# A change to a kernel

A Trainium2 kernel in Tile for eight cores. Each change is traced through the code before it is run; then its result is given, and at the end why.

## The inputs

From the reference program:

~~~python
kernel_name = 'mk_seq_preln_d1_jaxref_r8_28afbf'
~~~

The reference program's inputs, by name, type and shape, before any split over the cores:

~~~text
L0_attn_x: bfloat16 [8, 1024, 128]
L0_attn_w_wave: bfloat16 [128, 24]
L0_attn_b_wave: bfloat16 [24]
L0_attn_w_query: bfloat16 [128, 128]
L0_attn_b_query: bfloat16 [128]
L0_attn_key_weight: bfloat16 [16]
L0_attn_w_se1: bfloat16 [128, 32]
L0_attn_b_se1: bfloat16 [32]
L0_attn_w_se2: bfloat16 [32, 128]
L0_attn_b_se2: bfloat16 [128]
L0_attn_w_out: bfloat16 [128, 128]
L0_ffn_shared_w1: bfloat16 [512, 128]
L0_ffn_shared_w2: bfloat16 [128, 512]
L0_ffn_experts_w1: bfloat16 [8, 512, 128]
L0_ffn_experts_w2: bfloat16 [8, 128, 512]
L0_ffn_gate_w: bfloat16 [8, 128]
~~~

## The kernel

This version passes the check below. Lines that stand in the diff are not repeated here, as marked.

~~~python
import numpy as np
import ml_dtypes
import concourse.bass as bass
import concourse.tile as tile
from concourse import mybir
F32 = mybir.dt.float32
BF16 = mybir.dt.bfloat16
U16 = mybir.dt.uint16
I16 = mybir.dt.int16
OP = mybir.AluOpType
ACT = mybir.ActivationFunctionType
AX = mybir.AxisListType
NT = 8
NA = 17
NE = 8
DELTA = 2.0 ** -12
def input_shard_spec():
    return {"L0_attn_x": (("core_a", "core_b", "hbm"), None, None)}
def _consts():
    bf = ml_dtypes.bfloat16
    ident = np.eye(128, dtype=np.float32)
    center = ident - 1.0 / 128
    m = np.arange(128, dtype=np.float32)
    lk = np.zeros((128, 7, 2, 128), np.float32)
    for di in range(7):
        d = di - 3
        for ab in range(2):
            lk[0:6:2, di, ab, :] = m + ab
            lk[1:6:2, di, ab, :] = -1.0
            lk[6:9, di, ab, :] = 128.0 * d
            lk[9, di, ab, :] = -DELTA
            lk[10, di, ab, :] = 0.5 if ab == 0 else -0.5
    cb = np.concatenate([ident, center, lk.reshape(128, -1)], axis=1).astype(bf)
    p = np.arange(128, dtype=np.float32)[:, None]
    t = np.arange(8, dtype=np.float32)[None, :]
    rep = lambda v: np.broadcast_to(np.asarray(v, np.float32)[None, :], (128, len(v)))
    cf = np.concatenate([
        p + 128 * t,
        p,
        rep(np.arange(-16, 17)),
        rep(np.arange(17)),
        rep(np.arange(8)),
        rep([-0.5]),
        rep(np.arange(17) - 100.0),
        (np.arange(128)[:, None] % 16 == np.arange(16)[None, :]),
        (np.arange(128)[:, None] // 16 == np.arange(8)[None, :]),
        rep([1e-5]),
    ], axis=1).astype(np.float32)
    return cb, cf
def kernel(tc, ins, outs):
    nc = tc.nc
    out = outs[0]
    x_d = ins["L0_attn_x"]
    cb_np, cf_np = _consts()
    cb_d = nc.inline_tensor(cb_np, name="cbf")
    cf_d = nc.inline_tensor(cf_np, name="cff")
    from contextlib import ExitStack
    with ExitStack() as st:
        const = st.enter_context(tc.sbuf_pool(name="const", bufs=1))
        work = st.enter_context(tc.sbuf_pool(name="work", bufs=1))
        rot = st.enter_context(tc.sbuf_pool(name="rot", bufs=2))
        ps_v = st.enter_context(tc.psum_pool(name="ps_v", bufs=2))
        ps_o = st.enter_context(tc.psum_pool(name="ps_o", bufs=1))
        ps_h = st.enter_context(tc.psum_pool(name="ps_h", bufs=4))
# ... lines 65 to 87 stand in the diff
        l_idx = cf[:, 0:8]
        l_loc = cf[:, 8:9]
        sgrid = cf[:, 9:42]
        agrid = cf[:, 42:59]
        eidx = cf[:, 59:67]
        nhalf = cf[:, 67:68]
# ... lines 94 to 112 stand in the diff
        w2v = ins["L0_ffn_experts_w2"].rearrange("e d h -> d e h")
        nc.sync.dma_start(out=w1n[:, 32:36, :], in_=ins["L0_ffn_shared_w1"].rearrange("(c p) d -> p c d", p=128))
        nc.sync.dma_start(out=w2n[:, 8, :], in_=ins["L0_ffn_shared_w2"][:, :])
        nc.sync.dma_start(out=w1n[:, 0:16, :], in_=w1v[:, 0:16, :])
# ... lines 117 to 134 stand in the diff
            L = 128 * (2 * w + 1)
            zpad = (L - 160 - 32 * a) // 2
            bufs = []
            for i in range(1):
                h = const.tile([128, 2, L], BF16, name=f"H{a}_{i}")
                if zpad > 0:
                    nc.gpsimd.memset(h[:, :, 0:zpad], 0.0)
# ... lines 142 to 282 stand in the diff
        t = work.tile(ST, F32, name="t")
        e = work.tile(ST, BF16, name="e")
        ne = work.tile(ST, BF16, name="ne")
        wt = const.tile(ST, BF16, name="wt")
        zsum = work.tile(SG, F32, name="zsum")
        zw = work.tile(SG, F32, name="zw")
        def table_exp(hh):
            eng = nc.vector if hh == 0 else nc.gpsimd
            q4 = slice(4 * hh, 4 * hh + 4)
            eng.tensor_tensor(out=t[:, q4], in0=ac[:, q4].unsqueeze(2).to_broadcast(S4), in1=g[:, q4].unsqueeze(3).to_broadcast(S4), op=OP.mult)
            eng.tensor_tensor(out=t[:, q4], in0=t[:, q4], in1=mx[:, q4].unsqueeze(3).to_broadcast(S4), op=OP.subtract)
            nc.scalar.activation(e[:, q4], t[:, q4], ACT.Exp)
        def table_norm(hh):
            eng = nc.vector if hh == 0 else nc.gpsimd
            q4 = slice(4 * hh, 4 * hh + 4)
            nc.vector.tensor_tensor(out=ne[:, q4], in0=e[:, q4], in1=cnt[:, q4].unsqueeze(2).to_broadcast(S4), op=OP.mult)
            nc.vector.tensor_reduce(out=zsum[:, q4], in_=ne[:, q4], axis=AX.X, op=OP.add)
            nc.vector.tensor_tensor(out=ne[:, q4], in0=ne[:, q4], in1=env[:, q4].unsqueeze(2).to_broadcast(S4), op=OP.mult)
            nc.vector.tensor_reduce(out=zw[:, q4], in_=ne[:, q4], axis=AX.X, op=OP.add)
            eng.tensor_tensor(out=e[:, q4], in0=e[:, q4], in1=env[:, q4].unsqueeze(2).to_broadcast(S4), op=OP.mult)
            nc.vector.scalar_tensor_tensor(out=zw[:, q4], in0=zsum[:, q4], scalar=1e-8, in1=zw[:, q4], op0=OP.mult, op1=OP.add)
            nc.vector.reciprocal(zw[:, q4], zw[:, q4])
            nc.vector.tensor_tensor(out=wt[:, q4], in0=e[:, q4], in1=zw[:, q4].unsqueeze(3).to_broadcast(S4), op=OP.mult)
        w1T = const.tile([128, 36, 128], BF16, name="w1T")
        w2T = const.tile([128, 36, 128], BF16, name="w2T")
        gwT = const.tile([128, 8], BF16, name="gwT")
        def moe_weights():
            pg = ps_h.tile([128, 8], BF16, name="pg", tag="h")
            nc.tensor.transpose(pg[:], gw[:], ident[0:8, 0:8])
            nc.scalar.copy(gwT[:], pg[:])
            for b0 in (32, 0, 8, 16, 24):
                nb = 4 if b0 == 32 else 8
                for src, dst in ((w1n, w1T), (w2n, w2T)):
                    pw = ps_h.tile([128, 8, 128], BF16, name="pw", tag="h")
                    for k in range(nb):
                        b = b0 + k
                        blk = src[:, b, :] if src is w1n else src[:, b // 4, 128 * (b % 4):128 * (b % 4) + 128]
# ... lines 320 to 362 stand in the diff
            for a0 in range(0, NA, 4):
                na = min(4, NA - a0)
                for a in range(a0, a0 + na):
                    hits(P, a)
                for j in range(2):
                    T = 2 * P + j
                    pv = ps_v.tile([128, 4, 128], F32, name="pv")
                    for a in range(a0, a0 + na):
                        bufs, w, zpad = HB[a]
                        H = bufs[0]
                        da = [d for d in range(-w, w + 1) if 0 <= T + d < NT]
                        for d in da:
                            nc.tensor.matmul(pv[:, a - a0, :], H[:, j, (w - d) * 128:(w - d) * 128 + 128], xn[:, T + d, :],
                                             start=(d == da[0]), stop=(d == da[-1]))
                    pd = rot.tile([128, 4, 128], BF16, name="pd", bufs=10)
                    nc.vector.tensor_tensor(out=pd[:, 0:na, :].rearrange("p a (h d) -> p a h d", h=8),
                                            in0=pv[:, 0:na, :].rearrange("p a (h d) -> p a h d", h=8),
                                            in1=wt[:, T, :, a0:a0 + na].rearrange("p h a -> p a h").unsqueeze(3).to_broadcast([128, na, 8, 16]), op=OP.mult)
                    pds.append((j, a0, na, pd))
            for j in range(2):
                for (jj, a0, na, pd) in pds:
                    if jj == j:
                        for a in range(a0, a0 + na):
                            nc.tensor.matmul(po[:, j, :], pd[:, a - a0, :], ident, start=(a == 0), stop=(a == NA - 1))
            nc.scalar.copy(og[P // 2][:, 2 * (P % 2):2 * (P % 2) + 2, :], po[:])
        ST2 = {}
        def post(G):
            ogf = og[G][:].rearrange("p t l -> p (t l)")
            pz1 = ps_h.tile([32, 512], F32, name="pz1", tag="h")
            nc.tensor.matmul(pz1[:], wse1[:], ogf, start=True, stop=True)
            s1 = rot.tile([32, 512], BF16, name="s1")
            nc.scalar.activation(s1[:], pz1[:], ACT.Silu, bias=bsef[0:32, 0:1])
            pz2 = ps_h.tile([128, 512], F32, name="pz2", tag="h")
            nc.tensor.matmul(pz2[:], wse2[:], s1[:], start=True, stop=True)
            s2 = rot.tile([128, 512], BF16, name="s2")
            nc.scalar.activation(s2[:], pz2[:], ACT.Tanh, bias=bsef[:, 1:2], scale=0.5)
            gt = rot.tile([128, 512], BF16, name="gt")
            nc.vector.scalar_tensor_tensor(out=gt[:], in0=s2[:], scalar=1.0, in1=ogf, op0=OP.add, op1=OP.mult)
            pw_o = ps_h.tile([128, 4, 128], F32, name="pw_o", tag="h")
            for i in range(4):
                nc.tensor.matmul(pw_o[:, i, :], gt[:, i::4], wout[:], start=True, stop=True)
            so = rot.tile([128, 4, 128], F32, name="so", bufs=2)
            nc.scalar.activation(so[:], pw_o[:], ACT.Silu, scale=0.5)
            x2 = work.tile([128, 4, 128], F32, name=f"x2{G}")
            nc.vector.tensor_tensor(out=x2[:], in0=so[:], in1=xr[:, G], op=OP.add)
            st2 = work.tile([128, 4, 6], F32, name=f"st2{G}")
            mv2 = work.tile([128, 4, 2], F32, name=f"mv2{G}")
            rstd2 = work.tile([128, 4], F32, name=f"rstd2{G}")
            for i in range(4):
                nc.vector.bn_stats(out=st2[:, i, :], in_=x2[:, i, :])
            for i in range(4):
                nc.vector.bn_aggr(out=mv2[:, i, :], in_=st2[:, i, :])
            nc.gpsimd.tensor_scalar(out=rstd2[:], in0=mv2[:, :, 1], scalar1=1e-5, scalar2=None, op0=OP.add)
            nc.gpsimd.tensor_tensor(out=rstd2[:], in0=rstd2[:], in1=nhalf.to_broadcast([128, 4]), op=OP.pow)
            xn2 = rot.tile([128, 4, 128], BF16, name="xn2")
            for i in range(4):
                nc.vector.tensor_scalar(out=xn2[:, i, :], in0=x2[:, i, :], scalar1=mv2[:, i, 0:1], scalar2=rstd2[:, i:i + 1],
                                        op0=OP.subtract, op1=OP.mult)
            px2 = ps_h.tile([128, 4, 128], BF16, name="px2", tag="h")
            for i in range(4):
                nc.tensor.transpose(px2[:, i, :], xn2[:, i, :], ident)
            xT2 = rot.tile([128, 512], BF16, name="xT2")
            nc.scalar.copy(xT2[:], px2[:].rearrange("p t l -> p (t l)"))
            pl = ps_h.tile([128, 4, 8], F32, name="pl", tag="h")
            for i in range(4):
                nc.tensor.matmul(pl[:, i, :], xT2[:, 128 * i:128 * i + 128], gwT[:], start=True, stop=True)
            lg = work.tile([128, 4, 8], F32, name=f"lg{G}")
            nc.vector.tensor_copy(lg[:], pl[:])
            top = work.tile([128, 4, 8], F32, name=f"top{G}")
            tix = work.tile([128, 4, 8], U16, name=f"tix{G}")
            for i in range(4):
                nc.vector.max(out=top[:, i, :], in_=lg[:, i, :])
                nc.vector.max_index(out=tix[:, i, :], in_max=top[:, i, :], in_values=lg[:, i, :])
            tif = work.tile([128, 4, 2], F32, name=f"tif{G}")
            nc.vector.tensor_copy(tif[:], tix[:, :, 0:2])
            gd = work.tile([128, 4], F32, name=f"gd{G}")
            nc.vector.tensor_tensor(out=gd[:], in0=top[:, :, 0], in1=top[:, :, 1], op=OP.subtract)
            g2 = work.tile([128, 4, 2], F32, name=f"g2{G}")
            nc.scalar.activation(gd[:], gd[:], ACT.Tanh, scale=0.5)
            nc.vector.tensor_scalar(out=g2[:, :, 0], in0=gd[:], scalar1=0.5, scalar2=0.5, op0=OP.mult, op1=OP.add)
            nc.vector.tensor_scalar(out=g2[:, :, 1], in0=gd[:], scalar1=-0.5, scalar2=0.5, op0=OP.mult, op1=OP.add)
            gates = work.tile([128, 4, 8], F32, name=f"gates{G}")
            gtmp = work.tile([128, 4, 8], F32, name=f"gtmp{G}")
            S8 = [128, 4, 8]
            for k, dst in ((0, gates), (1, gtmp)):
                nc.vector.tensor_tensor(out=dst[:], in0=eidx.unsqueeze(1).to_broadcast(S8), in1=tif[:, :, k:k + 1].to_broadcast(S8), op=OP.is_equal)
                nc.vector.tensor_tensor(out=dst[:], in0=dst[:], in1=g2[:, :, k:k + 1].to_broadcast(S8), op=OP.mult)
            nc.vector.tensor_tensor(out=gates[:], in0=gates[:], in1=gtmp[:], op=OP.add)
            acc = work.tile([128, 4, 128], F32, name=f"acc{G}")
            ob = const.tile([128, 4, 128], BF16, name=f"ob{G}")
            ST2[G] = (x2, xT2, gates, acc, ob)
        def experts(G, exs):
            x2, xT2, gates, acc, ob = ST2[G]
            for ex in exs:
                hs = rot.tile([128, 4, 512], BF16, name="hs", bufs=3)
                for c in range(4):
                    ph = ps_h.tile([128, 512], F32, name="ph", tag="h")
                    nc.tensor.matmul(ph[:], w1T[:, 4 * ex + c, :], xT2[:], start=True, stop=True)
                    nc.scalar.activation(hs[:, c, :], ph[:], ACT.Silu)
                py = ps_y.tile([128, 4, 128], F32, name="py", tag="py")
                for i in range(4):
                    for c in range(4):
                        nc.tensor.matmul(py[:, i, :], hs[:, c, 128 * i:128 * i + 128], w2T[:, 4 * ex + c, :], start=(c == 0), stop=(c == 3))
                if ex == 8:
                    nc.vector.tensor_tensor(out=acc[:], in0=py[:], in1=x2[:], op=OP.add)
                else:
                    dst = ob if ex == 7 else acc
                    for i in range(4):
                        nc.vector.scalar_tensor_tensor(out=dst[:, i, :], in0=py[:, i, :], scalar=gates[:, i, ex:ex + 1], in1=acc[:, i, :],
                                                       op0=OP.mult, op1=OP.add)
        every = [w1n[:, 0:32, :].rearrange("p (r k) d -> p r (k d)", r=8), w2n[:, 0:8, :]]
        def send(G):
            ob = ST2[G][4]
            with tc.collective(replica_groups=[list(range(8))], shared_outs=[every[G]], sems=1) as cc:
                (recv,) = cc.sems
                cc.remote_dma_broadcast_einops(every[G], ob[:].rearrange("p t d -> p (t d)"), remote_sem=recv, repeat="R p f -> S p R f")
                cc.wait_inc(recv, 16, acquire=[every[G]])
# ... lines 480 to 498 stand in the diff
        post(1)
        experts(0, [2, 3, 4, 5, 6, 7])
        send(0)
        experts(1, [8, 0, 1, 2, 3, 4, 5, 6, 7])
        send(1)
~~~

## The check

Each version is built for the chip and then run in the instruction-level simulator with its race detector on. The run must end, and the outputs must be finite and agree with the reference within bounds. A version can fail by a data race, a semaphore race, a deadlock, NaN or inf, wrong values, a read of memory that it has not written, or a refusal by the build. The simulator fills memory that was never written with NaN and refuses most reads of bytes that still belong to an earlier tile. Tile gives a tile its slot at its first write; tiles of one tag take their slots in the order in which the code first writes them, while other ready work may be reordered; a deadlock over slots is found when the kernel is built.

## Change 1, to the kernel above

~~~diff
--- before.py
+++ after.py
@@ -65,23 +65,23 @@
         ps_y = st.enter_context(tc.psum_pool(name="ps_y", bufs=1))
         xs = const.tile([128, NT, 128], BF16, name="xs")
         x_v = x_d[0].rearrange("(t p) d -> p t d", p=128)
+        cb1 = const.tile([128, 256], BF16, name="cb1")
         nc.sync.dma_start(out=xs[:, 0:4, :], in_=x_v[:, 0:4, :])
+        nc.scalar.dma_start(out=cb1[:], in_=cb_d[:, 0:256])
         nc.sync.dma_start(out=xs[:, 4:8, :], in_=x_v[:, 4:8, :])
+        wcat = const.tile([128, 152], BF16, name="wcat")
+        nc.scalar.dma_start(out=wcat[:, 24:152], in_=ins["L0_attn_w_query"][:, :])
+        nc.gpsimd.dma_start(out=wcat[:, 0:24], in_=ins["L0_attn_w_wave"][:, :])
+        bcat = const.tile([128, 40], BF16, name="bcat")
+        nc.gpsimd.dma_start(out=bcat[:, 0:24], in_=ins["L0_attn_b_wave"][:].partition_broadcast(128))
         NCF = cf_np.shape[1]
-        cb1 = const.tile([128, 256], BF16, name="cb1")
-        nc.scalar.dma_start(out=cb1[:], in_=cb_d[:, 0:256])
-        wcat = const.tile([128, 152], BF16, name="wcat")
-        nc.scalar.dma_start(out=wcat[:, 0:24], in_=ins["L0_attn_w_wave"][:, :])
-        nc.scalar.dma_start(out=wcat[:, 24:152], in_=ins["L0_attn_w_query"][:, :])
-        bcat = const.tile([128, 40], BF16, name="bcat")
-        bq = const.tile([128, 1], BF16, name="bq")
-        nc.gpsimd.dma_start(out=bcat[:, 0:24], in_=ins["L0_attn_b_wave"][:].partition_broadcast(128))
         cf = const.tile([128, NCF], F32, name="cf")
         nc.sync.dma_start(out=cf[:], in_=cf_d[:, :])
-        nc.gpsimd.dma_start(out=bq[:], in_=ins["L0_attn_b_query"][:].unsqueeze(1))
-        nc.gpsimd.dma_start(out=bcat[:, 24:40], in_=ins["L0_attn_key_weight"][:].partition_broadcast(128))
         cb2 = const.tile([12, 7 * 2 * 128], BF16, name="cb2")
         nc.sync.dma_start(out=cb2[:], in_=cb_d[0:12, 256:256 + 7 * 2 * 128])
+        bq = const.tile([128, 1], BF16, name="bq")
+        nc.sync.dma_start(out=bq[:], in_=ins["L0_attn_b_query"][:].unsqueeze(1))
+        nc.sync.dma_start(out=bcat[:, 24:40], in_=ins["L0_attn_key_weight"][:].partition_broadcast(128))
         ident = cb1[:, 0:128]
         center = cb1[:, 128:256]
         lk = cb2[:].rearrange("k (d a m) -> k d a m", d=7, a=2)
@@ -94,19 +94,6 @@
         agm = cf[:, 68:85]
         kmask = cf[:, 85:101]
         hmask = cf[:, 101:109]
-        eps = cf[:, 109:110]
-        wse1 = const.tile([128, 32], BF16, name="wse1")
-        nc.sync.dma_start(out=wse1[:], in_=ins["L0_attn_w_se1"][:, :])
-        wse2 = const.tile([32, 128], BF16, name="wse2")
-        nc.scalar.dma_start(out=wse2[:], in_=ins["L0_attn_w_se2"][:, :])
-        bse1 = const.tile([32, 1], BF16, name="bse1")
-        bse2 = const.tile([128, 1], BF16, name="bse2")
-        nc.sync.dma_start(out=bse1[:], in_=ins["L0_attn_b_se1"][:].unsqueeze(1))
-        nc.scalar.dma_start(out=bse2[:], in_=ins["L0_attn_b_se2"][:].unsqueeze(1))
-        wout = const.tile([128, 128], BF16, name="wout")
-        nc.sync.dma_start(out=wout[:], in_=ins["L0_attn_w_out"][:, :])
-        gw = const.tile([8, 128], BF16, name="gw")
-        nc.scalar.dma_start(out=gw[:], in_=ins["L0_ffn_gate_w"][:, :])
         w1n = const.tile([128, 36, 128], BF16, name="w1n")
         w2n = const.tile([128, 9, 512], BF16, name="w2n")
         w1v = ins["L0_ffn_experts_w1"].rearrange("e (c p) d -> p (e c) d", p=128)
@@ -117,18 +104,25 @@
         nc.sync.dma_start(out=w2n[:, 0:4, :], in_=w2v[:, 0:4, :])
         nc.sync.dma_start(out=w1n[:, 16:32, :], in_=w1v[:, 16:32, :])
         nc.sync.dma_start(out=w2n[:, 4:8, :], in_=w2v[:, 4:8, :])
+        wse1 = const.tile([128, 32], BF16, name="wse1")
+        nc.sync.dma_start(out=wse1[:], in_=ins["L0_attn_w_se1"][:, :])
+        wse2 = const.tile([32, 128], BF16, name="wse2")
+        nc.sync.dma_start(out=wse2[:], in_=ins["L0_attn_w_se2"][:, :])
+        bse1 = const.tile([32, 1], BF16, name="bse1")
+        bse2 = const.tile([128, 1], BF16, name="bse2")
+        nc.sync.dma_start(out=bse1[:], in_=ins["L0_attn_b_se1"][:].unsqueeze(1))
+        nc.sync.dma_start(out=bse2[:], in_=ins["L0_attn_b_se2"][:].unsqueeze(1))
+        wout = const.tile([128, 128], BF16, name="wout")
+        nc.sync.dma_start(out=wout[:], in_=ins["L0_attn_w_out"][:, :])
+        gw = const.tile([8, 128], BF16, name="gw")
+        nc.sync.dma_start(out=gw[:], in_=ins["L0_ffn_gate_w"][:, :])
         xr = const.tile([128, 2, 4, 128], BF16, name="xr")
         nc.sync.dma_start(out=xr[:], in_=x_d[0].rearrange("(g p i) d -> p g i d", g=2, i=4))
         bcf = const.tile([128, 24], F32, name="bcf")
-        nc.gpsimd.tensor_copy(bcf[:], bcat[:, 0:24])
         bqf = const.tile([128, 1], F32, name="bqf")
-        nc.gpsimd.tensor_copy(bqf[:], bq[:])
         keys = const.tile([128, 8], F32, name="keys")
         kcol = const.tile([128, 17], F32, name="kcol")
-        nc.gpsimd.tensor_tensor(out=kcol[:, 0:16], in0=bcat[:, 24:40], in1=kmask, op=OP.mult)
         bsef = const.tile([128, 2], F32, name="bsef")
-        nc.gpsimd.tensor_copy(bsef[0:32, 0:1], bse1[:])
-        nc.gpsimd.tensor_scalar(out=bsef[:, 1:2], in0=bse2[:], scalar1=0.5, scalar2=None, op0=OP.mult)
         HB = []
         for a in range(NA):
             w = 1 if a < 8 else (2 if a < 16 else 3)
@@ -142,141 +136,199 @@
                     nc.gpsimd.memset(h[:, :, L - zpad:L], 0.0)
                 bufs.append(h)
             HB.append((bufs, w, zpad))
-        warm = const.tile([128, 1], F32, name="warm")
-        nc.vector.memset(warm[:], 0.0)
-        nc.scalar.activation(warm[:], warm[:], ACT.Sqrt)
+        PC = {}
+        def codes(P, js=(0, 1)):
+            dmax = 3 if P < 3 else 1
+            dmin = -3 if P > 0 else -1
+            if P not in PC:
+                c0 = 112 if dmax == 3 else (3 - dmax) * 128
+                c1 = 784 if dmin == -3 else (3 - dmin) * 128 + 128
+                PC[P] = (rot.tile([128, 2, 2, 896], I16, name="AB", bufs=2), rot.tile([128, 2, 896], BF16, name="C", bufs=2),
+                         rot.tile([128, 2, 160], BF16, name="C0", bufs=2), c0, c1)
+            AB = PC[P][0]
+            for j in js:
+                for ab in range(2):
+                    parts = [[d for d in (3, 2, 1, 0) if d <= dmax], [d for d in (-1, -2, -3) if d >= dmin]]
+                    for dl in parts:
+                        pu = ps_h.tile([128, 512], F32, name="pu", tag="h")
+                        o = 0
+                        first = None
+                        for d in dl:
+                            l0, l1 = (112, 128) if d == 3 else ((0, 16) if d == -3 else (0, 128))
+                            if first is None:
+                                first = (3 - d) * 128 + l0
+                            nc.tensor.matmul(pu[:, o:o + l1 - l0], lk[0:11, d + 3, ab, :], rows[0:11, 2 * P + j, l0:l1], start=True, stop=True)
+                            o += l1 - l0
+                        nc.scalar.copy(AB[:, j, ab, first:first + o], pu[:, 0:o])
+        def products(P):
+            AB, C, C0, c0, c1 = PC[P]
+            nc.vector.tensor_tensor(out=C[:, :, c0:c1], in0=AB[:, :, 0, c0:c1], in1=AB[:, :, 1, c0:c1], op=OP.mult)
+            nc.vector.tensor_tensor(out=C0[:], in0=AB[:, :, 0, 368:528], in1=AB[:, :, 1, 368:528], op=OP.add)
+        def hits(P, a):
+            _, C, C0, c0, c1 = PC[P]
+            bufs, w, zpad = HB[a]
+            H = bufs[0]
+            b0 = (3 - w) * 128
+            lo = max(b0 + zpad, c0)
+            hi = min(b0 + zpad + 160 + 32 * a, c1)
+            if a == 0:
+                nc.vector.tensor_scalar(out=H[:, :, 368 - b0:528 - b0], in0=C0[:], scalar1=0.0, scalar2=None, op0=OP.is_equal)
+            else:
+                nc.vector.tensor_scalar(out=H[:, :, lo - b0:hi - b0], in0=C[:, :, lo:hi], scalar1=float(a * a), scalar2=None, op0=OP.is_equal)
         px = ps_h.tile([128, NT, 128], BF16, name="px", tag="h")
         xT = const.tile([128, NT, 128], BF16, name="xT")
-        for hh in range(2):
+        warm = const.tile([128, 2], F32, name="warm")
+        whi = const.tile([128, 152], BF16, name="whi")
+        wlo = const.tile([128, 152], BF16, name="wlo")
+        stats = work.tile([128, NT, 6], F32, name="stats")
+        mv = work.tile([128, NT, 2], F32, name="mv")
+        rstd = work.tile([128, NT], F32, name="rstd")
+        xn = const.tile([128, NT, 128], BF16, name="xn")
+        rhl = work.tile([128, 2, NT], BF16, name="rhl")
+        rb = work.tile([128, NT * 128], F32, name="rb")
+        zT = work.tile([128, NT * 128], F32, name="zT")
+        SW = [128, NT, 24]
+        zw_ = work.tile(SW, F32, name="zw_")
+        th = work.tile([128, NT, 3, 8], F32, name="th")
+        s3 = work.tile([128, NT, 3], F32, name="s3")
+        fr = work.tile([128, NT], F32, name="fr")
+        lp = work.tile([128, NT], F32, name="lp")
+        lpg = work.tile([128, NT], F32, name="lpg")
+        dec = work.tile([128, NT], F32, name="dec")
+        rd = work.tile([128, NT], F32, name="rd")
+        rq = work.tile([128, NT, 2], F32, name="rq")
+        sp = work.tile([128, NT, 12], BF16, name="sp")
+        r1 = work.tile([128, NT, 2], F32, name="r1")
+        r2 = work.tile([128, NT, 2], F32, name="r2")
+        rows = work.tile([12, NT, 128], BF16, name="rows")
+        def transpose_x(hh):
             for i in range(4 * hh, 4 * hh + 4):
                 nc.tensor.transpose(px[:, i, :], xs[:, i, :], ident)
             nc.scalar.copy(xT[:, 4 * hh:4 * hh + 4, :], px[:, 4 * hh:4 * hh + 4, :])
-        pc = ps_h.tile([128, 152], F32, name="pc", tag="h")
-        nc.tensor.matmul(pc[:], center, wcat[:], start=True, stop=True)
-        whi = const.tile([128, 152], BF16, name="whi")
-        nc.scalar.copy(whi[:], pc[:])
-        wlo = const.tile([128, 152], BF16, name="wlo")
-        nc.vector.tensor_tensor(out=wlo[:], in0=pc[:], in1=whi[:], op=OP.subtract)
-        stats = work.tile([128, NT, 6], F32, name="stats")
-        mv = work.tile([128, NT, 2], F32, name="mv")
-        rstd = work.tile([128, NT], F32, name="rstd")
-        for i in range(NT):
-            nc.vector.bn_stats(out=stats[:, i, :], in_=xs[:, i, :])
-        for i in range(NT):
-            nc.vector.bn_aggr(out=mv[:, i, :], in_=stats[:, i, :])
-        nc.scalar.activation(rstd[:], mv[:, :, 1], ACT.Sqrt, bias=eps)
-        nc.vector.reciprocal(rstd[:], rstd[:])
-        pzw = ps_y.tile([128, NT, 24], F32, name="pzw", tag="py")
-        for i in range(NT):
-            nc.tensor.matmul(pzw[:, i, :], xT[:, i, :], whi[:, 0:24], start=True, stop=False)
-            nc.tensor.matmul(pzw[:, i, :], xT[:, i, :], wlo[:, 0:24], start=False, stop=True)
-        SW = [128, NT, 24]
-        zw_ = work.tile(SW, F32, name="zw_")
-        nc.vector.tensor_tensor(out=zw_[:], in0=pzw[:], in1=rstd[:].unsqueeze(2).to_broadcast(SW), op=OP.mult)
-        nc.vector.tensor_tensor(out=zw_[:], in0=zw_[:], in1=bcf[:].unsqueeze(1).to_broadcast(SW), op=OP.add)
-        nc.scalar.activation(zw_[:], zw_[:], ACT.Silu)
-        th = work.tile([128, NT, 3, 8], F32, name="th")
-        zw4 = zw_[:].rearrange("p t (k h) -> p t k h", k=3)
-        nc.scalar.activation(th[:, :, 0:3:2, :], zw4[:, :, 0:3:2, :], ACT.Tanh, scale=0.5)
-        nc.scalar.activation(th[:, :, 1, :], zw4[:, :, 1, :], ACT.Tanh)
-        s3 = work.tile([128, NT, 3], F32, name="s3")
-        nc.vector.tensor_reduce(out=s3[:], in_=th[:], axis=AX.X, op=OP.add)
-        fr = work.tile([128, NT], F32, name="fr")
-        nc.vector.tensor_scalar(out=fr[:], in0=s3[:, :, 0], scalar1=7.5 / 8, scalar2=8.5, op0=OP.mult, op1=OP.add)
-        lp = work.tile([128, NT], F32, name="lp")
-        nc.vector.tensor_scalar(out=lp[:], in0=s3[:, :, 1], scalar1=2.0, scalar2=l_loc, op0=OP.mult, op1=OP.add)
-        rq = work.tile([128, NT, 2], F32, name="rq")
-        nc.vector.reciprocal(rq[:, :, 0], fr[:])
-        nc.vector.tensor_tensor(out=rq[:, :, 1], in0=lp[:], in1=rq[:, :, 0], op=OP.mult)
-        sp = work.tile([128, NT, 12], BF16, name="sp")
-        nc.gpsimd.memset(sp[:, :, 10:12], 1.0)
-        r1 = work.tile([128, NT, 2], F32, name="r1")
-        r2 = work.tile([128, NT, 2], F32, name="r2")
-        nc.vector.tensor_copy(sp[:, :, 0:2], rq[:])
-        nc.vector.tensor_tensor(out=r1[:], in0=rq[:], in1=sp[:, :, 0:2], op=OP.subtract)
-        nc.gpsimd.tensor_copy(sp[:, :, 6:10:3], sp[:, :, 0:1].to_broadcast([128, NT, 2]))
-        nc.vector.tensor_copy(sp[:, :, 2:4], r1[:])
-        nc.vector.tensor_tensor(out=r2[:], in0=r1[:], in1=sp[:, :, 2:4], op=OP.subtract)
-        nc.vector.tensor_copy(sp[:, :, 4:6], r2[:])
-        nc.vector.tensor_copy(sp[:, :, 8], r2[:, :, 0])
-        nc.vector.tensor_copy(sp[:, :, 7], r1[:, :, 0])
-        rows = work.tile([12, NT, 128], BF16, name="rows")
-        pr = ps_h.tile([12, NT, 128], BF16, name="pr", tag="h")
-        for hh in range(2):
-            for i in range(4 * hh, 4 * hh + 4):
+        def normalize(tiles):
+            for i in tiles:
+                nc.vector.tensor_scalar(out=xn[:, i, :], in0=xs[:, i, :], scalar1=mv[:, i, 0:1], scalar2=rstd[:, i:i + 1],
+                                        op0=OP.subtract, op1=OP.mult)
+        order = {mybir.EngineType.PE, mybir.EngineType.Activation, mybir.EngineType.DVE}
+        with tc.manual_schedule(engines=order):
+            nc.vector.memset(warm[:, 0:1], 0.0)
+            nc.vector.memset(warm[:, 1:2], 1e-5)
+            eps = warm[:, 1:2]
+            nc.gpsimd.tensor_copy(bcf[:], bcat[:, 0:24])
+            nc.gpsimd.memset(sp[:, :, 10:12], 1.0)
+            nc.scalar.activation(warm[:, 0:1], warm[:, 0:1], ACT.Sqrt)
+            transpose_x(0)
+            pc = ps_h.tile([128, 152], F32, name="pc", tag="h")
+            nc.tensor.matmul(pc[:], center, wcat[:], start=True, stop=True)
+            nc.scalar.copy(whi[:], pc[:])
+            transpose_x(1)
+            for i in range(NT):
+                nc.vector.bn_stats(out=stats[:, i, :], in_=xs[:, i, :])
+            for i in range(NT):
+                nc.vector.bn_aggr(out=mv[:, i, :], in_=stats[:, i, :])
+            nc.vector.tensor_tensor(out=wlo[:], in0=pc[:], in1=whi[:], op=OP.subtract)
+            nc.scalar.activation(rstd[:], mv[:, :, 1], ACT.Sqrt, bias=eps)
+            nc.vector.reciprocal(rstd[:], rstd[:])
+            nc.vector.tensor_copy(rhl[:, 0], rstd[:])
+            pzw = ps_y.tile([128, NT, 24], F32, name="pzw", tag="py")
+            for i in range(NT):
+                nc.tensor.matmul(pzw[:, i, :], xT[:, i, :], whi[:, 0:24], start=True, stop=False)
+                nc.tensor.matmul(pzw[:, i, :], xT[:, i, :], wlo[:, 0:24], start=False, stop=True)
+            nc.vector.tensor_tensor(out=zw_[:], in0=pzw[:], in1=rstd[:].unsqueeze(2).to_broadcast(SW), op=OP.mult)
+            nc.vector.tensor_tensor(out=rhl[:, 1], in0=rstd[:], in1=rhl[:, 0], op=OP.subtract)
+            nc.vector.tensor_tensor(out=zw_[:], in0=zw_[:], in1=bcf[:].unsqueeze(1).to_broadcast(SW), op=OP.add)
+            nc.scalar.activation(zw_[:], zw_[:], ACT.Silu)
+            zw4 = zw_[:].rearrange("p t (k h) -> p t k h", k=3)
+            nc.scalar.activation(th[:, :, 0:3:2, :], zw4[:, :, 0:3:2, :], ACT.Tanh, scale=0.5)
+            nc.scalar.activation(th[:, :, 1, :], zw4[:, :, 1, :], ACT.Tanh)
+            normalize(range(0, 4))
+            pzs = []
+            for hh in range(2):
+                prb = ps_h.tile([128, 512], F32, name="prb", tag="h")
+                for i in range(4):
+                    for k in range(2):
+                        nc.tensor.matmul(prb[:, 128 * i:128 * i + 128], rhl[:, k, 4 * hh + i:4 * hh + i + 1].to_broadcast([128, 128]), ident,
+                                         start=(k == 0), stop=(k == 1))
+                nc.scalar.copy(rb[:, 512 * hh:512 * hh + 512], prb[:])
+                pz = ps_v.tile([128, 512], F32, name="pz", tag="pv")
+                xh = xT[:, 4 * hh:4 * hh + 4, :].rearrange("p t l -> p (t l)")
+                nc.tensor.matmul(pz[:], whi[:, 24:152], xh, start=True, stop=False)
+                nc.tensor.matmul(pz[:], wlo[:, 24:152], xh, start=False, stop=True)
+                pzs.append(pz)
+            nc.vector.tensor_reduce(out=s3[:], in_=th[:], axis=AX.X, op=OP.add)
+            nc.vector.tensor_scalar(out=fr[:], in0=s3[:, :, 0], scalar1=7.5 / 8, scalar2=8.5, op0=OP.mult, op1=OP.add)
+            nc.vector.tensor_scalar(out=lp[:], in0=s3[:, :, 1], scalar1=2.0, scalar2=l_loc, op0=OP.mult, op1=OP.add)
+            nc.vector.reciprocal(rq[:, :, 0], fr[:])
+            nc.vector.scalar_tensor_tensor(out=lpg[:], in0=s3[:, :, 1], scalar=2.0, in1=l_idx, op0=OP.mult, op1=OP.add)
+            nc.vector.tensor_tensor(out=rq[:, :, 1], in0=lp[:], in1=rq[:, :, 0], op=OP.mult)
+            nc.vector.tensor_scalar(out=dec[:], in0=s3[:, :, 2], scalar1=4.75 / 8, scalar2=5.25, op0=OP.mult, op1=OP.add)
+            nc.vector.tensor_copy(sp[:, :, 0:2], rq[:])
+            nc.vector.tensor_scalar(out=dec[:], in0=dec[:], scalar1=0.1, scalar2=None, op0=OP.max)
+            nc.vector.tensor_tensor(out=r1[:], in0=rq[:], in1=sp[:, :, 0:2], op=OP.subtract)
+            nc.vector.reciprocal(rd[:], dec[:])
+            nc.vector.tensor_copy(sp[:, :, 2:4], r1[:])
+            nc.vector.tensor_copy(sp[:, :, 6:10:3], sp[:, :, 0:1].to_broadcast([128, NT, 2]))
+            nc.vector.tensor_tensor(out=r2[:], in0=r1[:], in1=sp[:, :, 2:4], op=OP.subtract)
+            nc.vector.tensor_copy(sp[:, :, 7], r1[:, :, 0])
+            nc.vector.tensor_copy(sp[:, :, 4:6], r2[:])
+            nc.vector.tensor_copy(sp[:, :, 8], r2[:, :, 0])
+            nc.vector.scalar_tensor_tensor(out=rd[:], in0=rd[:], scalar=-1.0, in1=fr[:], op0=OP.mult, op1=OP.mult)
+            pr = ps_h.tile([12, NT, 128], BF16, name="pr", tag="h")
+            for i in range(NT):
                 nc.tensor.transpose(pr[:, i, :], sp[:, i, :], ident)
-            nc.scalar.copy(rows[:, 4 * hh:4 * hh + 4, :], pr[:, 4 * hh:4 * hh + 4, :])
-        xn = const.tile([128, NT, 128], BF16, name="xn")
-        for i in range(NT):
-            nc.gpsimd.tensor_scalar(out=xn[:, i, :], in0=xs[:, i, :], scalar1=mv[:, i, 0:1], scalar2=rstd[:, i:i + 1],
-                                    op0=OP.subtract, op1=OP.mult)
-        rhl = work.tile([128, 2, NT], BF16, name="rhl")
-        nc.vector.tensor_copy(rhl[:, 0], rstd[:])
-        nc.vector.tensor_tensor(out=rhl[:, 1], in0=rstd[:], in1=rhl[:, 0], op=OP.subtract)
-        rb = work.tile([128, NT * 128], F32, name="rb")
-        zT = work.tile([128, NT * 128], F32, name="zT")
-        pq = ps_y.tile([128, NT, 8], F32, name="pq", tag="py")
-        nc.vector.tensor_reduce(out=kcol[:, 16:17], in_=kcol[:, 0:16], axis=AX.X, op=OP.add)
-        nc.vector.tensor_scalar(out=keys[:], in0=hmask, scalar1=kcol[:, 16:17], scalar2=None, op0=OP.mult)
-        for hh in range(2):
-            cs = slice(512 * hh, 512 * hh + 512)
-            prb = ps_h.tile([128, 512], F32, name="prb", tag="h")
-            for i in range(4):
-                for k in range(2):
-                    nc.tensor.matmul(prb[:, 128 * i:128 * i + 128], rhl[:, k, 4 * hh + i:4 * hh + i + 1].to_broadcast([128, 128]), ident,
-                                     start=(k == 0), stop=(k == 1))
-            nc.scalar.copy(rb[:, cs], prb[:])
-            pz = ps_h.tile([128, 512], F32, name="pz", tag="h")
-            xh = xT[:, 4 * hh:4 * hh + 4, :].rearrange("p t l -> p (t l)")
-            nc.tensor.matmul(pz[:], whi[:, 24:152], xh, start=True, stop=False)
-            nc.tensor.matmul(pz[:], wlo[:, 24:152], xh, start=False, stop=True)
-            nc.vector.tensor_tensor(out=zT[:, cs], in0=pz[:], in1=rb[:, cs], op=OP.mult)
-            nc.scalar.activation(zT[:, cs], zT[:, cs], ACT.Silu, bias=bqf[:])
-            for i in range(4 * hh, 4 * hh + 4):
+            SH = [128, NT, 33]
+            pos = work.tile(SH, F32, name="pos")
+            nc.gpsimd.tensor_tensor(out=pos[:], in0=sgrid.unsqueeze(1).to_broadcast(SH), in1=fr[:].unsqueeze(2).to_broadcast(SH), op=OP.mult)
+            nc.gpsimd.tensor_tensor(out=pos[:], in0=pos[:], in1=lpg[:].unsqueeze(2).to_broadcast(SH), op=OP.add)
+            SA = [128, NT, NA]
+            enx = work.tile(SA, F32, name="enx")
+            nc.gpsimd.tensor_tensor(out=enx[:], in0=agrid.unsqueeze(1).to_broadcast(SA), in1=rd[:].unsqueeze(2).to_broadcast(SA), op=OP.mult)
+            nc.gpsimd.tensor_copy(bqf[:], bq[:])
+            nc.gpsimd.tensor_tensor(out=kcol[:, 0:16], in0=bcat[:, 24:40], in1=kmask, op=OP.mult)
+            for hh in range(2):
+                cs = slice(512 * hh, 512 * hh + 512)
+                nc.vector.tensor_tensor(out=zT[:, cs], in0=pzs[hh][:], in1=rb[:, cs], op=OP.mult)
+            nc.scalar.copy(rows[:, 0:2, :], pr[:, 0:2, :])
+            for hh in range(2):
+                cs = slice(512 * hh, 512 * hh + 512)
+                nc.scalar.activation(zT[:, cs], zT[:, cs], ACT.Silu, bias=bqf[:])
+            codes(0, (0,))
+            nc.vector.tensor_reduce(out=kcol[:, 16:17], in_=kcol[:, 0:16], axis=AX.X, op=OP.add)
+            nc.vector.tensor_scalar(out=keys[:], in0=hmask, scalar1=kcol[:, 16:17], scalar2=None, op0=OP.mult)
+            v1 = work.tile(SH, F32, name="v1")
+            nc.vector.tensor_scalar(out=v1[:], in0=pos[:], scalar1=-DELTA, scalar2=None, op0=OP.is_ge)
+            vld = work.tile(SH, F32, name="vld")
+            nc.vector.scalar_tensor_tensor(out=vld[:], in0=pos[:], scalar=1024.0 - DELTA, in1=v1[:], op0=OP.is_lt, op1=OP.mult)
+            cnt = work.tile(SA, BF16, name="cnt")
+            nc.vector.tensor_copy(cnt[:, :, 0:1], vld[:, :, 16:17])
+            nc.vector.tensor_tensor(out=cnt[:, :, 1:17], in0=vld[:, :, 17:33], in1=vld[:, :, 0:16][:, :, ::-1], op=OP.add)
+            ok = work.tile(SA, F32, name="ok")
+            nc.vector.tensor_scalar(out=ok[:], in0=cnt[:], scalar1=0.0, scalar2=None, op0=OP.is_gt)
+            am = work.tile(SA, F32, name="am")
+            am2 = work.tile(SA, F32, name="am2")
+            amx = work.tile([128, NT, 2], F32, name="amx")
+            nc.vector.tensor_tensor(out=am[:], in0=ok[:], in1=agrid.unsqueeze(1).to_broadcast(SA), op=OP.mult)
+            nc.vector.tensor_tensor(out=am2[:], in0=ok[:], in1=agm.unsqueeze(1).to_broadcast(SA), op=OP.mult)
+            nc.vector.tensor_reduce(out=amx[:, :, 1], in_=am[:], axis=AX.X, op=OP.max)
+            nc.vector.tensor_reduce(out=amx[:, :, 0], in_=am2[:], axis=AX.X, op=OP.min)
+            normalize(range(4, 5))
+            nc.vector.tensor_scalar(out=amx[:, :, 0], in0=amx[:, :, 0], scalar1=100.0, scalar2=None, op0=OP.add)
+            ac = work.tile(SA, F32, name="ac")
+            nc.vector.tensor_tensor(out=ac[:], in0=agrid.unsqueeze(1).to_broadcast(SA), in1=amx[:, :, 0:1].to_broadcast(SA), op=OP.max)
+            nc.vector.tensor_tensor(out=ac[:], in0=ac[:], in1=amx[:, :, 1:2].to_broadcast(SA), op=OP.min)
+            SG = [128, NT, 8]
+            pq = ps_y.tile([128, NT, 8], F32, name="pq", tag="py")
+            g = work.tile(SG, F32, name="g")
+            for i in range(NT):
                 nc.tensor.matmul(pq[:, i, :], zT[:, 128 * i:128 * i + 128], keys[:], start=True, stop=True)
-        lpg = work.tile([128, NT], F32, name="lpg")
-        nc.vector.scalar_tensor_tensor(out=lpg[:], in0=s3[:, :, 1], scalar=2.0, in1=l_idx, op0=OP.mult, op1=OP.add)
-        dec = work.tile([128, NT], F32, name="dec")
-        nc.vector.tensor_scalar(out=dec[:], in0=s3[:, :, 2], scalar1=4.75 / 8, scalar2=5.25, op0=OP.mult, op1=OP.add)
-        SH = [128, NT, 33]
-        pos = work.tile(SH, F32, name="pos")
-        nc.gpsimd.tensor_tensor(out=pos[:], in0=sgrid.unsqueeze(1).to_broadcast(SH), in1=fr[:].unsqueeze(2).to_broadcast(SH), op=OP.mult)
-        nc.gpsimd.tensor_tensor(out=pos[:], in0=pos[:], in1=lpg[:].unsqueeze(2).to_broadcast(SH), op=OP.add)
-        v1 = work.tile(SH, F32, name="v1")
-        nc.vector.tensor_scalar(out=v1[:], in0=pos[:], scalar1=-DELTA, scalar2=None, op0=OP.is_ge)
-        vld = work.tile(SH, F32, name="vld")
-        nc.vector.scalar_tensor_tensor(out=vld[:], in0=pos[:], scalar=1024.0 - DELTA, in1=v1[:], op0=OP.is_lt, op1=OP.mult)
-        SA = [128, NT, NA]
-        cnt = work.tile(SA, BF16, name="cnt")
-        nc.vector.tensor_copy(cnt[:, :, 0:1], vld[:, :, 16:17])
-        nc.vector.tensor_tensor(out=cnt[:, :, 1:17], in0=vld[:, :, 17:33], in1=vld[:, :, 0:16][:, :, ::-1], op=OP.add)
-        ok = work.tile(SA, F32, name="ok")
-        nc.vector.tensor_scalar(out=ok[:], in0=cnt[:], scalar1=0.0, scalar2=None, op0=OP.is_gt)
-        am = work.tile(SA, F32, name="am")
-        am2 = work.tile(SA, F32, name="am2")
-        nc.gpsimd.tensor_tensor(out=am[:], in0=ok[:], in1=agrid.unsqueeze(1).to_broadcast(SA), op=OP.mult)
-        amx = work.tile([128, NT, 2], F32, name="amx")
-        nc.gpsimd.tensor_tensor(out=am2[:], in0=ok[:], in1=agm.unsqueeze(1).to_broadcast(SA), op=OP.mult)
-        nc.vector.tensor_reduce(out=amx[:, :, 1], in_=am[:], axis=AX.X, op=OP.max)
-        nc.vector.tensor_reduce(out=amx[:, :, 0], in_=am2[:], axis=AX.X, op=OP.min)
-        nc.vector.tensor_scalar(out=amx[:, :, 0], in0=amx[:, :, 0], scalar1=100.0, scalar2=None, op0=OP.add)
-        ac = work.tile(SA, F32, name="ac")
-        nc.vector.tensor_tensor(out=ac[:], in0=agrid.unsqueeze(1).to_broadcast(SA), in1=amx[:, :, 0:1].to_broadcast(SA), op=OP.max)
-        nc.vector.tensor_tensor(out=ac[:], in0=ac[:], in1=amx[:, :, 1:2].to_broadcast(SA), op=OP.min)
-        rd = work.tile([128, NT], F32, name="rd")
-        nc.vector.tensor_scalar(out=dec[:], in0=dec[:], scalar1=0.1, scalar2=None, op0=OP.max)
-        nc.vector.reciprocal(rd[:], dec[:])
-        nc.vector.scalar_tensor_tensor(out=rd[:], in0=rd[:], scalar=-1.0, in1=fr[:], op0=OP.mult, op1=OP.mult)
-        enx = work.tile(SA, F32, name="enx")
-        nc.gpsimd.tensor_tensor(out=enx[:], in0=agrid.unsqueeze(1).to_broadcast(SA), in1=rd[:].unsqueeze(2).to_broadcast(SA), op=OP.mult)
-        SG = [128, NT, 8]
-        g = work.tile(SG, F32, name="g")
-        nc.vector.scalar_tensor_tensor(out=g[:], in0=pq[:], scalar=0.25, in1=fr[:].unsqueeze(2).to_broadcast(SG), op0=OP.mult, op1=OP.mult)
-        mx = work.tile(SG, F32, name="mx")
-        mx2 = work.tile(SG, F32, name="mx2")
-        nc.vector.tensor_tensor(out=mx[:], in0=g[:], in1=amx[:, :, 0:1].to_broadcast(SG), op=OP.mult)
-        nc.vector.tensor_tensor(out=mx2[:], in0=g[:], in1=amx[:, :, 1:2].to_broadcast(SG), op=OP.mult)
-        nc.vector.tensor_tensor(out=mx[:], in0=mx[:], in1=mx2[:], op=OP.max)
+            codes(0, (1,))
+            nc.vector.scalar_tensor_tensor(out=g[:], in0=pq[:], scalar=0.25, in1=fr[:].unsqueeze(2).to_broadcast(SG), op0=OP.mult, op1=OP.mult)
+            mx = work.tile(SG, F32, name="mx")
+            mx2 = work.tile(SG, F32, name="mx2")
+            nc.vector.tensor_tensor(out=mx[:], in0=g[:], in1=amx[:, :, 0:1].to_broadcast(SG), op=OP.mult)
+            nc.vector.tensor_tensor(out=mx2[:], in0=g[:], in1=amx[:, :, 1:2].to_broadcast(SG), op=OP.mult)
+            nc.vector.tensor_tensor(out=mx[:], in0=mx[:], in1=mx2[:], op=OP.max)
+            nc.scalar.copy(rows[:, 2:8, :], pr[:, 2:8, :])
         ST = [128, NT, 8, NA]
         S4 = [128, 4, 8, NA]
         env = work.tile(SA, BF16, name="env")
@@ -320,43 +372,6 @@
                         nc.tensor.transpose(pw[:, k, :], blk, ident)
                     nc.scalar.copy(dst[:, b0:b0 + nb, :], pw[:, 0:nb, :])
         og = [const.tile([128, 4, 128], BF16, name=f"og{G}") for G in range(2)]
-        PC = {}
-        def codes(P):
-            dmax = 3 if P < 3 else 1
-            dmin = -3 if P > 0 else -1
-            AB = rot.tile([128, 2, 2, 896], I16, name="AB", bufs=2)
-            c0 = 112 if dmax == 3 else (3 - dmax) * 128
-            c1 = 784 if dmin == -3 else (3 - dmin) * 128 + 128
-            for j in range(2):
-                for ab in range(2):
-                    parts = [[d for d in (3, 2, 1, 0) if d <= dmax], [d for d in (-1, -2, -3) if d >= dmin]]
-                    for dl in parts:
-                        pu = ps_h.tile([128, 512], F32, name="pu", tag="h")
-                        o = 0
-                        first = None
-                        for d in dl:
-                            l0, l1 = (112, 128) if d == 3 else ((0, 16) if d == -3 else (0, 128))
-                            if first is None:
-                                first = (3 - d) * 128 + l0
-                            nc.tensor.matmul(pu[:, o:o + l1 - l0], lk[0:11, d + 3, ab, :], rows[0:11, 2 * P + j, l0:l1], start=True, stop=True)
-                            o += l1 - l0
-                        nc.scalar.copy(AB[:, j, ab, first:first + o], pu[:, 0:o])
-            C = rot.tile([128, 2, 896], BF16, name="C", bufs=2)
-            nc.vector.tensor_tensor(out=C[:, :, c0:c1], in0=AB[:, :, 0, c0:c1], in1=AB[:, :, 1, c0:c1], op=OP.mult)
-            C0 = rot.tile([128, 2, 160], BF16, name="C0", bufs=2)
-            nc.vector.tensor_tensor(out=C0[:], in0=AB[:, :, 0, 368:528], in1=AB[:, :, 1, 368:528], op=OP.add)
-            PC[P] = (C, C0, c0, c1)
-        def hits(P, a):
-            C, C0, c0, c1 = PC[P]
-            bufs, w, zpad = HB[a]
-            H = bufs[0]
-            b0 = (3 - w) * 128
-            lo = max(b0 + zpad, c0)
-            hi = min(b0 + zpad + 160 + 32 * a, c1)
-            if a == 0:
-                nc.vector.tensor_scalar(out=H[:, :, 368 - b0:528 - b0], in0=C0[:], scalar1=0.0, scalar2=None, op0=OP.is_equal)
-            else:
-                nc.vector.tensor_scalar(out=H[:, :, lo - b0:hi - b0], in0=C[:, :, lo:hi], scalar1=float(a * a), scalar2=None, op0=OP.is_equal)
         def pair(P):
             po = ps_o.tile([128, 2, 128], F32, name="po")
             pds = []
@@ -480,19 +495,25 @@
             ov = out[:, 512 * G:512 * G + 512, :].rearrange("r (p i) d -> p r (i d)", i=4)
             nc.sync.dma_start(out=ov[:, 0:4], in_=every[G][:, 0:4])
             nc.scalar.dma_start(out=ov[:, 4:8], in_=every[G][:, 4:8])
-        codes(0)
-        table_exp(0)
-        nc.scalar.activation(env[:], enx[:], ACT.Exp)
-        table_exp(1)
+        with tc.manual_schedule(engines=order):
+            table_exp(0)
+            nc.scalar.activation(env[:], enx[:], ACT.Exp)
+            table_exp(1)
+            products(0)
         table_norm(0)
         codes(1)
+        products(1)
         pair(0)
         table_norm(1)
+        nc.gpsimd.tensor_copy(bsef[0:32, 0:1], bse1[:])
+        nc.gpsimd.tensor_scalar(out=bsef[:, 1:2], in0=bse2[:], scalar1=0.5, scalar2=None, op0=OP.mult)
         moe_weights()
         codes(2)
+        products(2)
         pair(1)
         post(0)
         codes(3)
+        products(3)
         pair(2)
         experts(0, [8, 0, 1])
         pair(3)
~~~

### Trace

1. The hunks, in order.
 - Hunk 1 moves small loads between the sync, scalar and gpsimd queues. `wcat[:, 0:24]` and `bcat[:, 0:24]` are loaded from gpsimd, and `bq` and `bcat[:, 24:40]` from sync.
 - Hunk 2 drops `eps = cf[:, 109:110]` and moves the `wse1` to `gw` loads away.
 - Hunk 3 sets them after the expert weights, all on sync, and removes the gpsimd conversions into `bcf`, `bqf`, `kcol` and `bsef`.
 - Hunk 4 rewrites the front part. It brings `codes`/`products`/`hits`, `transpose_x`, `normalize` and a `tc.manual_schedule` block over PE, ACT and DVE. Tag `"h"` (4 buffers) now holds `px`, `pc`, two `prb`, `pr` and eight `pu`; `pz` moves to tag `"pv"` (2 buffers); `xn` is written through `normalize`.
 - Hunk 5 removes the old `codes` and `hits`.
 - Hunk 6 issues the tail: a second manual block, `products(P)` calls, and the late `bsef` writes.

2. Loads. `wcat` is 152 columns: `[0:24]` from gpsimd and `[24:152]` from scalar, complete before `matmul(pc[:], center, wcat[:])` through tracked dependencies. `bcat` is 24 + 16 = 40 columns, also complete. `bq` is loaded before `tensor_copy(bqf[:], bq[:])` in code order. None of these loads casts in the printed code: the destinations are BF16 for the weights and F32 for `cf`, as before. Nothing is missing here.

3. Does every converted constant still have its writer? `bcf` is written by the gpsimd copy in the block, before the add into `zw_`. `bqf` and `kcol[:, 0:16]` are written on gpsimd before the Silu with `bias=bqf[:]` and the reduce into `kcol[:, 16:17]`. `bsef` is written after `table_norm(1)` and read in `post(0)`, which comes later. `eps` is now `warm[:, 1:2]`, set by `memset(warm[:, 1:2], 1e-5)` before the Sqrt that takes it as bias. All four have their bytes in time.

4. `codes(0, (0,))` runs after `copy(rows[:, 0:2, :], pr[:, 0:2, :])`. It reads `rows[0:11, 2 * P + j, l0:l1]`, which is row tile 0; `codes(0, (1,))` reads row tile 1. Both are covered by the early copy. `codes(1)` reads tiles 2 and 3, written by the last copy of the block, `rows[:, 2:8, :]`. These reads hold.

5. AB coverage. P = 0: `dmax` 3, `dmin` -1, so c0 = 112 and c1 = 4·128 + 128 = 640. The first part writes 112..512 (16 + 3·128 = 400 columns) and the second 512..640. `products(0)` reads 112..640, and 368..528 for C0. P = 3: `dmax` 1 gives c0 = 256, and d = 1, 0 write 256..512; d = -1, -2, -3 write 512..784, with c1 = 784. P = 1 spans 112..784. Every column read is written, and both j of P = 0 are done before `products(0)`.

6. Can tag `"h"` block? `pr` is first written after both `prb` tiles, and is held until `copy(rows[:, 2:8, :], ...)`, which follows both `codes(0, ...)` calls in the fixed ACT order. In between there are 4 + 4 `pu` tiles. `px` is freed by the copy in `transpose_x(1)`, `pc` by the `wlo` subtract, and each `prb` by its `rb` copy. So with `pr` holding one of four slots, three stay for `pu`, each freed by its own ACT copy. Slots come from a pool of free ones, so the fourth `pu` can take the slot of an earlier `pu`; it does not need the slot of `pr`. Only a fixed ring would send it there, and nothing printed shows one.

7. The other PSUM tags: `pz` takes both `"pv"` buffers, each read by the `zT` multiply before any `pv` in `pair(0)`. `pzw` is read by the `zw_` multiply before `pq` takes the one `"py"` buffer. The tile order in the code is consistent with the three engines' fixed order, so no wait points backwards here.

8. `xn`: which tiles are written? The old code ran `for i in range(NT)` on gpsimd, so tiles 0..7. The new one is
 `def normalize(tiles): for i in tiles: ... out=xn[:, i, :]`.
 Its calls are `normalize(range(0, 4))`, which gives tiles 0, 1, 2, 3, and `normalize(range(4, 5))`, which gives tile 4. Is there a third call for 5, 6 and 7? Hunk 4 goes on from the second call with `amx`, `ac`, `pq`, `g`, `mx` and the `rows` copy, and has none. Hunk 5 only removes lines. Hunk 6 lists the tail as far as `pair(3)`: `table_exp`, `env`, `products`, `table_norm`, `codes`, `pair`, `bsef`, `moe_weights`, `post`, `experts`; the unchanged lines after it call `post`, `experts` and `send`. None calls `normalize`. The unchanged functions `table_exp`, `table_norm`, `post`, `experts` and `send` do not write `xn`; `post` writes `xn2`, another tile. All left-out lines stand in the hunks, so the list of writers is complete: `xn[:, 5:8, :]` has none.

9. Who reads them? In `pair`: `matmul(pv[:, a - a0, :], H[...], xn[:, T + d, :], ...)` with `da = [d for d in range(-w, w + 1) if 0 <= T + d < NT]`.
 - `pair(0)`: T = 0 and 1. The largest w is 3 (a = 16), so T + d reaches 1 + 3 = 4. All reads are within 0..4.
 - `pair(1)`: T = 2 with w = 3 (a = 16) reaches tile 5; T = 3 with w = 2 (a = 8..15) reaches tile 5, and with w = 3 tile 6. For the group a0 = 8, T = 3, d = 2, the operand is `xn[:, 5, :]`.
 - `pair(3)`: T = 6 and 7 read tiles 5, 6 and 7 even with w = 1.

 `xn` comes from `const`, with `bufs=1` and its own name, so no earlier writer of that tile could have left values there.

10. Could zeros in `H` save the product? The moving operand itself holds fill that was never written; in the simulator that is NaN, and NaN times zero is still NaN in the accumulation. The read is also independent of the schedule, because no order of the existing instructions supplies a write.

11. The remaining places: `rd`, `lpg` and `dec` are moved earlier on DVE, and each is computed before its reader (`enx`, `pos`). `sp[:, :, 6:10:3]` is written on DVE from `sp[:, :, 0:1]`, after the copy that fills it. `sp` indices 0..11 are all written: 0-1, 2-3, 4-5, 6 and 9, 7, 8, 10-11. These close.

12. Weighing: the slot question in step 6 closes on free slots. The missing writes of step 8 are certain on every schedule, first met in `pair(1)` at tile 5, before any output is formed. The forecast is a read of memory never written. The same fault would spread as NaN through `pv` and on to the outputs if the read itself were let through, so NaN is the second reading.

Verdict before the run: it reads memory that it has not written, or goes out of bounds (chance of passing: 3 in 100).

### Result

The version read memory that it had not written, or went out of bounds.

~~~text
concourse.bass_interp.WorkerFailure: Worker process crashed during simulation: 1 (exit code 1), 2 (exit code 1), 3 (exit code 1), 4 (exit code 1), 5 (exit code 1), 6 (exit code 1), 7 (exit code 1), 8 (exit code 1)
Worker 1 raised RuntimeError: Attempt to read data for sbuf tensor xn_214 (id: 51) accessed memory that's uninitialized
(The other workers' errors are in this exception's `raised`, and on stderr.)
~~~

## Trying a fix

Step 8 found this fault: `xn_214` in the message is the tile `xn`, whose tiles 5 to 7 no `normalize` call writes. A repair can normalize them before `pair(1)`; the tail, ahead of `pair(0)`, leaves both manual orders as they are.

~~~diff
--- before.py
+++ after.py
@@ -502,4 +502,5 @@
             products(0)
         table_norm(0)
+        normalize(range(5, 8))
         codes(1)
         products(1)
~~~

The three calls `range(0, 4)`, `range(4, 5)` and `range(5, 8)` cover all eight tiles once, before the first matmul that reads tile 5. The inputs `xs`, `mv` and `rstd` are whole and are single tiles under their own names, so no slot or space is added. What remains is a fault that the stopped run hid, in the later pairs or in the numbers; the trace closed those places, so a pass is likely. Chance of passing: 90 in 100.

The patched version passed the check.

The run confirms that the third range completes `xn`: the whole program passes, and no second fault shows behind the first. It was not run on a chip. The patch cures the fault and adds no wait beyond those that the new writes and their readers need. It gives up no part of the change; the three calls cover 0 to 7, so no further place needs mending.

## Why change 1 failed

The rule that decides is the check's: a plain matmul's read of bytes that nothing has written is refused. Before the change `for i in range(NT)` wrote all the tiles in one loop, which protected every later read. A chip makes no such refusal: the code leaves those tiles without normalized values, so whatever SBUF held would enter the sums for `po`, though that was not run.

The trace in hindsight. The cause was reached in step 8, and step 9 placed its first readers in `pair(1)`; these two steps decide the case, and they hold. Step 6 rested on a guess about how slots are handed out. The patched version keeps those tags and that order and builds, so that doubt is settled for the build. The reordered loads, constants and `rows` copies of steps 2 to 4 pass there too, within the whole version and not tested alone.

To carry over. When a loop over all tiles is turned into a helper called on ranges, add up the ranges over every call site and compare the union with every index that a reader forms, here `T + d` from 0 to `NT` - 1.
